# A change to a kernel

A Trainium2 kernel in raw Bass. Each change is traced through the code before it is run; then its result is given, and at the end why.

## The inputs

From the reference program:

~~~python
kernel_name = 'mk_recurrent_d1_jaxref_r4_894da2'
_drawn_inputs = setup_inputs
def setup_inputs(seed: int=0):
    np.random.seed(seed)
    _w = jnp.asarray
    def _L0_attn_setup():
        import jax, jax.numpy as jnp
        import numpy as np
        HIDDEN = 512
        KEY = 512
        EPS = 1e-05
        key = jax.random.key(seed)
        k1, k2, k3 = jax.random.split(key, 3)
        B, S = (4, 512)
        x = jax.random.normal(k1, (B, S, HIDDEN), dtype=jnp.float32)
        bq = 1.0 / np.sqrt(HIDDEN)
        qkv = jax.random.uniform(k2, (HIDDEN, KEY * 3), minval=-bq, maxval=bq, dtype=jnp.float32)
        bo = 1.0 / np.sqrt(KEY)
        o_proj = jax.random.uniform(k3, (KEY, HIDDEN), minval=-bo, maxval=bo, dtype=jnp.float32)
        gamma = jnp.ones((HIDDEN,), dtype=jnp.float32)
        beta = jnp.zeros((HIDDEN,), dtype=jnp.float32)
        return {'x': x, 'qkv': qkv, 'o_proj': o_proj, 'gamma': gamma, 'beta': beta}
    _L0_attn_in = _L0_attn_setup()
    def _L0_ffn_setup():
        import jax, jax.numpy as jnp
        import numpy as np
        from jax import lax
        E = 8
        K = 2
        D = 512
        H = 352
        NS = 2
        B, T = (2, 512)
        EPS = 1e-20
        HS = H * NS
        def _silu(v):
            return v * jax.nn.sigmoid(v)
        key = jax.random.key(seed)
        ks = jax.random.split(key, 8)
        s = 0.02
        return {'x': jax.random.normal(ks[0], (B, T, D), jnp.float32), 'router_w': jax.random.normal(ks[1], (E, D), jnp.float32) * 0.006, 'wg': jax.random.normal(ks[2], (E, D, H), jnp.float32) * s, 'wu': jax.random.normal(ks[3], (E, D, H), jnp.float32) * s, 'wd': jax.random.normal(ks[4], (E, H, D), jnp.float32) * s, 'sg': jax.random.normal(ks[5], (D, HS), jnp.float32) * s, 'su': jax.random.normal(ks[6], (D, HS), jnp.float32) * s, 'sd': jax.random.normal(ks[7], (HS, D), jnp.float32) * s}
    _L0_ffn_in = _L0_ffn_setup()
    _d = {'L0_attn_x': _L0_attn_in['x'], 'L0_attn_qkv': _L0_attn_in['qkv'], 'L0_attn_o_proj': _L0_attn_in['o_proj'], 'L0_attn_gamma': _L0_attn_in['gamma'], 'L0_attn_beta': _L0_attn_in['beta'], 'L0_ffn_router_w': _L0_ffn_in['router_w'], 'L0_ffn_wg': _L0_ffn_in['wg'], 'L0_ffn_wu': _L0_ffn_in['wu'], 'L0_ffn_wd': _L0_ffn_in['wd'], 'L0_ffn_sg': _L0_ffn_in['sg'], 'L0_ffn_su': _L0_ffn_in['su'], 'L0_ffn_sd': _L0_ffn_in['sd']}
    _x0 = _d['L0_attn_x']
    _d['L0_attn_x'] = jax.random.normal(jax.random.fold_in(jax.random.key(seed), 1), (4, 1024, 512), dtype=_x0.dtype)
    del _x0
    return _d
def setup_inputs(seed=0):
    import zlib
    import numpy as np
    out = dict(_drawn_inputs(seed))
    spreads = {'L0_attn_gamma': (1.0, 0.6), 'L0_attn_beta': (0.0, 0.8)}
    factors = {'L0_attn_qkv': 8.0,
     'L0_attn_o_proj': 8.0,
     'L0_ffn_router_w': 4.543,
     'L0_ffn_wg': 3.986,
     'L0_ffn_wu': 3.902,
     'L0_ffn_wd': 3.905}
    for name, (base, spread) in spreads.items():
        noise = np.random.default_rng([zlib.crc32(name.encode()), seed]).standard_normal(out[name].shape)
        drawn = base * np.exp(spread * noise) if base else spread * noise
        out[name] = jnp.asarray(drawn.astype(out[name].dtype))
    for name, factor in factors.items():
        out[name] = (out[name] * factor).astype(out[name].dtype)
    return out
~~~

## The kernel

This version passes the check below. Parts that the changes do not touch are left out, as marked.

~~~python
from contextlib import ExitStack
import concourse.bass as bass
from concourse import mybir
F32, F16 = mybir.dt.float32, mybir.dt.float16
I32, U32 = mybir.dt.int32, mybir.dt.uint32
ALU = mybir.AluOpType
ACT = mybir.ActivationFunctionType
AX = mybir.AxisListType.X
P = 128
S_XN = 64.0
S_W = 256.0
S_H = 16.0
S_QKVO = 64.0
S_FOLD = 16.0
S_Q = 4.0
# ... lines 16 to 18 left out
def mixture_attention_kernel(nc, x, qkv, o_proj, gamma, beta, router_w, wg, wu, wd, sg, su, sd, out):
    B, S, D = x.shape
    E, _, H = wg.shape
    N = B * S
    KC = D // P
    NT = N // P
    HC = -(-H // P)
    HP = HC * P
    HR = H - (HC - 1) * P
    NS = sg.shape[1] // H
    SLOT_TILES = 2 * NT + E - 1
    X_FLAT = x.rearrange("b s d -> (b s) d")
    OUT_FLAT = out.rearrange("b s d -> (b s) d")
    ROW = 2 * D + 16
    xn_rows = nc.dram_tensor("xn_rows", [N, ROW], F16, kind="Internal").ap()
    bias_row = nc.dram_tensor("bias_row", [D], F32, kind="Internal").ap()
# ... lines 35 to 37 left out
    with ExitStack() as ctx:
        def sb(name, shape, dt):
            return ctx.enter_context(nc.sbuf_tensor(name, shape, dt))
        def sem(name):
            return ctx.enter_context(nc.semaphore(name))
        def wait(eng, s, value):
            if not (isinstance(value, int) and value <= 0):
                eng.wait_ge(s, value)
# ... lines 46 to 50 left out
        wide = [ctx.enter_context(nc.psum_tensor(f"pair{i}", [P, 1024], F32)) for i in range(2)]
        banks = [wide[i // 2][:, (i % 2) * 512:(i % 2 + 1) * 512] for i in range(4)]
        banks += [ctx.enter_context(nc.psum_tensor(f"bank{i}", [P, 512], F32)) for i in range(4, 8)]
# ... lines 54 to 65 left out
        bias_v = sb("bias_v", [P, KC], F32)
# ... lines 67 to 98 left out
        w_in, end = carve(0, [E, KC, 2, 2 * H], F16)
        w_down, end = carve(end, [E, HC, 2, D], F16)
# ... lines 101 to 107 left out
        x16, end = carve_ring(end, 2, [ROW], F16)
        xt, end = carve_ring(end, 2, [2, KC, P], F16)
        sbuf, end = carve_ring(end, 2, [H], F32)
        h_parts, end = carve_ring(end, 2, [2, HP], F16)
        ht, end = carve_ring(end, 2, [2, HC, P], F16)
        y_out, end = carve(end, [D], F32)
        xb_at = end
        xb, end = carve_ring(end, 2, [D], F32)
        in_stage_at = end
        in_stage, end = carve_ring(end, 2, [2 * H], F32)
        spare_at = end
        xt_spare, end = carve(end, [2, KC, P], F16)
        xt.append(xt_spare)
        down_stage, end = carve(end, [D], F32)
        spare_end = end
        shared_in, end = carve(end, [NS, KC, 2, 2 * H + E], F16)
        shared_down, end = carve(end, [NS, HC, 2, D], F16)
# ... lines 125 to 130 left out
        DEFERRED = (5, 9, 13, 17, 21, 25)
        USUAL = [n for n in range(NT) if n not in DEFERRED]
        LATE = len(USUAL)
        x_loaded = [sem(f"x_loaded{u}") for u in range(2)]
        fold_stored = sem("fold_stored")
        bias_stored = sem("bias_stored")
# ... lines 137 to 157 left out
        shared_lo = sem("shared_w_lo")
# ... lines 159 to 168 left out
        IN_SPLITS = 2 * NS
        def split_hi(act, n):
            loaded, count, src, target = splits[n]
            act.wait_ge(loaded, count)
            nc.scalar.activation(target(0), src, ACT.Copy, scale=S_W).then_inc(shared_hi, 1)
        def split_lo(dve, n):
            loaded, count, src, target = splits[n]
            dve.wait_ge(shared_hi, n + 1)
            nc.vector.scalar_tensor_tensor(target(1), src, S_W, target(0), ALU.mult, ALU.subtract
                                           ).then_inc(shared_lo, 1)
# ... lines 179 to 183 left out
        def stats(dve, t):
            u = t % 2
            dve.wait_ge(x_loaded[u], (t // 2 + 1) * 16)
            nc.vector.bn_stats(moments[:, u, :], xb[u]).then_inc(stats_step, 1)
            wait_apart(dve, stats_step, 3 * t + 1, norm_consts, NORM_CONSTS)
            nc.vector.bn_aggr(mean_var[:, u, :], moments[:, u, :]).then_inc(stats_step, 1)
            dve.wait_ge(stats_step, 3 * t + 2)
            nc.vector.scalar_tensor_tensor(variances[:, u, :], var_slope[:, :], mean_var[:, u, 1:2], var_floor[:, :],
                                           ALU.mult, ALU.add).then_inc(var_ready, 1)
            nc.vector.tensor_copy(mean[:, t:t + 1], mean_var[:, u, 0:1]).then_inc(stats_step, 1)
# ... lines 194 to 231 left out
        PARTS = ((0, 0), (0, 1), (1, 0))
        def fold_programs():
# ... lines 234 to 262 left out
            ident_ready = sem("ident_ready")
# ... lines 264 to 270 stand in the diff
            affine_kept = sem("affine_kept")
            group_done = sem("fold_group_done")
            hi_done = sem("fold_hi_done")
            lo_done = sem("fold_lo_done")
            small_step = sem("fold_small_step")
            ab_done = sem("ab_done")
            uw_done = sem("uw_done")
            bias_made = sem("bias_made")
# ... lines 279 to 288 stand in the diff
                kind, m, n = groups[g]
                if kind == "turn":
                    return turned[:, m, n], S_QKVO
                if kind == "split_v":
# ... lines 293 to 303 left out
            def sync(sp):
# ... lines 305 to 307 left out
                for i in range(2):
                    rows = slice(i * KC // 2, (i + 1) * KC // 2)
                    sp.dma_start(w_qkv[:, rows, D:2 * D], q_rows[:, rows, D:2 * D]).then_inc(k_loaded[i], 16)
                sp.dma_start(xb[0], X_FLAT[0:P, :]).then_inc(x_loaded[0], 16)
# ... lines 312 to 319 stand in the diff
                    raw, w = ((raw_gate, sg), (raw_up, su))[m]
# ... lines 321 to 324 left out
                for k in range(KC):
                    sp.wait_ge(lo_done, made("split_v", 2, k))
# ... lines 327 to 341 left out
            def store_piece(sp, i):
                if i < 2 * KC:
                    m, n = i // KC, i % KC
# ... lines 345 to 354 stand in the diff
                pool.affine_select(out=ident, in_=ident, compare_op=ALU.not_equal, fill=1.0, base=0,
# ... lines 356 to 373 left out
            def tensor(pe):
# ... lines 375 to 381 left out
                def turn_small():
                    pe.wait_ge(small_loaded, 48)
                    pe.wait_ge(lo_done, made("turn", 1, 1))
                    for c in range(KC):
                        pe.transpose(small[:, c * E:(c + 1) * E], rw[0:E, c * P:(c + 1) * P], ident[0:E, 0:E])
                    pe.transpose(small[:, KC * E:KC * E + 2 * KC], affine_rows[0:2 * KC, :],
                                 ident[0:2 * KC, 0:2 * KC]).then_inc(small_turned, 1)
                def product(m, n):
                    bank = banks[bank_of[on_pe.index(("product", m, n))]]
                    q = m * KC + n
# ... lines 392 to 399 stand in the diff
                        for i, (a, b) in enumerate(PARTS):
                            left, right = ((turned[:, 0, c, a], turned[:, 1, c, b]) if m == 0 else
                                           (v_turned[:, a, c], o_split[:, c, b]))
                            last = pe.matmul(bank[:, :], left[:, n * P:(n + 1) * P], right,
                                             start=(c == 0 and i == 0), stop=(c == KC - 1 and i == 2))
                    last.then_inc(group_done, 1)
                def beta_products():
# ... lines 407 to 416 left out
                def bias_folds():
# ... lines 418 to 427 left out
                    last.then_inc(uw_done, 1)
# ... lines 429 to 434 left out
                for n in range(KC):
# ... lines 436 to 449 stand in the diff
                act.dma_start(affine_rows[KC:2 * KC, :], beta.rearrange("(c p) -> c p", p=P)).then_inc(small_loaded, 16)
                def high(kind, m, n):
                    g = groups.index((kind, m, n))
# ... lines 453 to 459 stand in the diff
                    if (kind, m, n) == ("product", 0, 0):
                        act.wait_ge(affine_kept, 4)
                    nc.scalar.activation(to[:, 0, :], group_source(g), ACT.Copy, scale=scale).then_inc(hi_done, 1)
# ... lines 463 to 470 left out
                for m in range(2):
                    for n in range(KC):
                        high("turn", m, n)
                for k in range(KC):
# ... lines 475 to 496 stand in the diff
                    g = groups.index((kind, m, n))
                    dve.wait_ge(hi_done, g + 1)
                    to, scale = group_target(g)
# ... lines 500 to 506 stand in the diff
                def split_small():
                    dve.wait_ge(affine_kept, 4)
                    v.scalar_tensor_tensor(router_part(1), rw_in, S_W, router_part(0), ALU.mult, ALU.subtract
                                           ).then_inc(small_step, 1)
                    v.tensor_scalar(beta_hi[:, :, 0], affine[:, 1, :], S_AB, None, ALU.mult).then_inc(small_step, 1)
                    dve.wait_ge(small_step, 2)
                    v.scalar_tensor_tensor(beta_hi[:, :, 1], affine[:, 1, :], S_AB, beta_hi[:, :, 0],
                                           ALU.mult, ALU.subtract).then_inc(small_step, 1)
# ... lines 515 to 524 left out
                def keep_bias():
                    dve.wait_ge(uw_done, 2)
                    v.tensor_reduce(uw.rearrange("p a c -> p (a c)"),
                                    small[:, uw_at:uw_at + 4 * KC].rearrange("p (n s) -> p n s", s=2),
                                    AX, ALU.add).then_inc(small_step, 1)
                    dve.wait_ge(small_step, 8)
                    v.scalar_tensor_tensor(bias_q[:, :], uw[:, 0, :], S_Q / (S_AB * S_QKVO),
# ... lines 532 to 568 stand in the diff
                    for bank, col, width in ((g_bank, 0, g_width), (u_bank, u_at, H)):
                        last = pe.matmul(bank[:, 0:width], xt[:, a, c, :], weights(c, b, col, width),
                                         start=(c == 0 and i == 0), stop=(c == KC - 1 and i == 2))
            return last
        def down(pe, ht, weights, bank, start, stop):
            for c in range(HC):
                for i, (a, b) in enumerate(PARTS):
                    last = pe.matmul(bank[:, :], ht[:, a, c, :], weights(c, b),
# ... lines 577 to 587 left out
        QT = S // P
# ... lines 589 to 607 left out
        def make_gates(dve):
# ... lines 609 to 617 left out
            gate_link(dve, v.tensor_tensor(gate[:, 1, :], g2, z, ALU.mult))
# ... lines 619 to 625 stand in the diff
            rank_bank, count_bank, token_bank = banks[5], banks[7], banks[5]
# ... lines 627 to 647 left out
            def routed_in(s):
                return range(USUAL[s] + 1, USUAL[s + 1] + 1) if s + 1 < LATE else ()
            def normal_in(s):
                return routed_in(s + 1)
# ... lines 652 to 656 left out
            def in_chunks(s):
                if s not in FULL:
                    return ()
                i, n = FULL.index(s), len(FULL)
                return range(i * E * KC // n, (i + 1) * E * KC // n)
            def down_chunks(s):
                return (s,) if s < E * HC else ()
# ... lines 664 to 669 left out
            W = SLOT_TILES
            RING = 3
# ... lines 672 to 859 left out
            with nc.Block() as block:
                @block.sync
                def _(sp):
# ... lines 863 to 937 left out
                    for s in range(NT):
# ... lines 939 to 953 left out
# ... lines 954 to 959 stand in the diff
# ... lines 960 to 1046 left out
                @block.tensor
# ... lines 1048 to 1053 stand in the diff
                            for i, (a, b) in enumerate(PARTS):
                                last = pe.matmul(logit_bank[d % 2][:, 0:E], xt[t % 3][:, a, c, :],
                                                 router_part(b)[:, c, :],
                                                 start=(c == 0 and i == 0), stop=(c == KC - 1 and i == 2))
                        last.then_inc(late_logits_done, 1)
# ... lines 1059 to 1096 left out
                    for s in range(NT):
                        for b in range(2):
# ... lines 1099 to 1101 left out
                            if s == 0:
                                fold_banks_free(pe, b)
                                pe.wait_ge(shared_lo, 2 * (b + 1))
                            unit_in(n, b)
                            if s > 0:
                                if s == 1:
# ... lines 1108 to 1113 stand in the diff
                                        late_router(DEFERRED.index(t))
# ... lines 1115 to 1152 left out
                def _(act):
                    def x_high(t):
                        u = t % 2
                        act.wait_ge(xn_ready, t + 1)
                        act.wait_ge(xn_stored[u], t // 2 * 16)
                        act.wait_ge(x_turned[(t - 2) % 3], ((t - 2) // 3 + 1) * 16)
                        keep_x_high(u)
                    def silu(n, b):
                        act.wait_ge(gu_done, n + 1)
                        wait(act, h_lo, n - 1)
                        t = (USUAL + list(DEFERRED))[n // 2]
                        nc.scalar.activation(sbuf[b], g_banks[b][:, 0:H], ACT.Silu,
                                             scale=unit[:, t, 0:1]).then_inc(silu_done, 1)
                    def h_high(n, b):
                        act.wait_ge(h_ready, n + 1)
                        wait(act, h_turned[b], n // 2 * 16)
                        nc.scalar.copy(h_parts[b][:, 0, 0:H], sbuf[b]).then_inc(h_hi, 1)
                    def in_high(i):
                        if i == 26:
                            act.wait_ge(fold_stored, 2 * KC * 16)
                        act.wait_ge(in_loaded[i % 2], (i // 2 + 1) * 32)
                        nc.scalar.activation(w_in_part(i, 0), in_stage[i % 2], ACT.Copy, scale=S_W).then_inc(in_hi, 1)
                    def down_high(i):
                        act.wait_ge(down_loaded, (i + 1) * 16)
                        nc.scalar.activation(w_down_part(i, 0), down_stage[0:down_rows(i % HC), :], ACT.Copy,
                                             scale=S_W).then_inc(down_hi, 1)
                    def y_copy(t):
# ... lines 1180 to 1194 stand in the diff
                            nc.scalar.activation(e2, g2, ACT.Exp).then_inc(exp_done, 1)
# ... lines 1196 to 1203 stand in the diff
                            x_high(t)
# ... lines 1205 to 1215 stand in the diff
                            act.wait_ge(h_turned[u], NT * 16)
                        else:
                            wait(act, slot_h_turned[u], k * 16)
                        nc.scalar.copy(h_parts[u][:, 0, 0:H], sbuf[u]).then_inc(slot_h_hi, 1)
# ... lines 1220 to 1247 left out
                def _(dve):
                    v = nc.vector
                    def hidden(n, b):
                        dve.wait_ge(silu_done, n + 1)
                        t = (USUAL + list(DEFERRED))[n // 2]
                        v.scalar_tensor_tensor(sbuf[b], u_banks[b][:, 0:H], unit[:, t, 1:2], sbuf[b],
                                               ALU.mult, ALU.mult).then_inc(h_ready, 1)
                    def h_low(n, b):
                        dve.wait_ge(h_hi, n + 1)
                        v.tensor_tensor(h_parts[b][:, 1, 0:H], sbuf[b], h_parts[b][:, 0, 0:H], ALU.subtract
                                        ).then_inc(h_lo, 1)
                    def in_low(i):
                        dve.wait_ge(in_hi, i + 1)
                        v.scalar_tensor_tensor(w_in_part(i, 1), in_stage[i % 2], S_W, w_in_part(i, 0),
                                               ALU.mult, ALU.subtract).then_inc(in_lo, 1)
                    def down_low(i):
                        dve.wait_ge(down_hi, i + 1)
                        v.scalar_tensor_tensor(w_down_part(i, 1), down_stage[0:down_rows(i % HC), :], S_W,
                                               w_down_part(i, 0), ALU.mult, ALU.subtract).then_inc(down_lo, 1)
                    def keep_logits(s):
                        t = USUAL[s]
                        v.tensor_scalar(logits[:, t, :], g_banks[0][:, H:H + E], unit[:, t, 0:1], None, ALU.mult
                                        ).then_inc(logits_kept, 1)
                    def keep_late_logits(d):
                        t = DEFERRED[d]
# ... lines 1273 to 1286 stand in the diff
                        for t in normal_in(s)[1:]:
                            stats(dve, t)
# ... lines 1289 to 1297 stand in the diff
                            down_low(i)
                        routing(dve, s, 0)
                        hidden(2 * s + 1, 1)
# ... lines 1301 to 1309 stand in the diff
                        v.scalar_tensor_tensor(sbuf[u], u_banks[u][:, 0:H], slot_unit[u][:, 1:2], sbuf[u],
# ... lines 1311 to 1320 left out
        def stage4():
# ... lines 1322 to 1327 left out
            G_GROUP, G_STEP = {6: 0, 9: 1, 12: 2}, {0: 3, 1: 4, 3: 5, 5: 6, 7: 7}
# ... lines 1329 to 1359 left out
            s_shifted = sem("s_shifted")
# ... lines 1361 to 1370 left out
            pv_done = sem("pv_done")
# ... lines 1372 to 1379 left out
            g_made = sem("g_made")
            xn_made = sem("xn_made")
            inv_ready = sem("inv_ready")
            s_made = sem("s_made")
# ... lines 1384 to 1389 stand in the diff
                return t // QT * QT + tile_of(t)
# ... lines 1391 to 1399 left out
            with nc.Block() as block:
                @block.sync
                def _(sp):
# ... lines 1403 to 1422 left out
                    def pass_on(t):
                        store_tile(t)
                        if t + X_AHEAD < NT:
                            load_x(t + X_AHEAD)
# ... lines 1427 to 1442 left out
                    for b in range(B):
                        early_part(b)
                        for n in range(QT):
# ... lines 1446 to 1451 left out
                            if n > 2:
# ... lines 1453 to 1461 stand in the diff
                    pool.wait_ge(causal_zeroed, 1)
                    pool.affine_select(out=causal, in_=causal, compare_op=ALU.is_ge, fill=-3e38, base=0,
                                       pattern=[[-1, P]], channel_multiplier=1).then_inc(causal_ready, 1)
                    def gather(t):
                        u = t % 2
                        for n in range(2):
                            wait(pool, y_loaded[n][u], t // 2 * 16)
# ... lines 1469 to 1486 left out
                        pool.tensor_tensor(c["res", u], c["s", t % S_AHEAD], c["x", t % X_AHEAD], ALU.add).then_inc(res_ready, 1)
# ... lines 1488 to 1491 left out
                    for b in range(B):
# ... lines 1493 to 1497 left out
                        for n in range(QT):
                            if n in BEGIN_STEP:
# ... lines 1500 to 1506 stand in the diff
                    def project(b, g_):
# ... lines 1508 to 1510 left out
                        if 2 <= g_ < 6:
                            wait(pe, exp_done, b * QT - 1 + (g_ - 2) // 2)
# ... lines 1513 to 1544 left out
                    def weigh(t):
                        i = tile_of(t)
                        pe.wait_ge(p_turned[t % 3], (t // 3 + 1) * 32)
                        wait(pe, s_made, t - 1)
                        if t % QT == 0:
                            pe.wait_ge(proj_lo, (t // QT + 1) * PG)
                        for k in range(i + 1):
                            for n, (a, r) in enumerate(PARTS):
# ... lines 1553 to 1558 stand in the diff
                            project(b, g_)
                            if g_ in WEIGH_GROUP and b > 0:
                                weigh(b * QT + WEIGH_GROUP[g_])
                            if g_ == PG - 2:
                                scores(b * QT)
                        for n in range(QT):
# ... lines 1565 to 1567 left out
                            if n + 1 == QT and b + 1 < B:
                                continue
# ... lines 1570 to 1576 stand in the diff
                        is_v, h, n = proj_group(g_)
# ... lines 1578 to 1581 left out
                        else:
                            wait(act, proj_lo, b * PG + z_free(g_))
# ... lines 1584 to 1607 left out
                    def end(t):
                        u = t % 2
                        act.wait_ge(f_ready, t + 1)
                        wait(act, g_made, t - 1)
                        nc.scalar.activation(c["th", u], c["f", u], ACT.Tanh, scale=0.5).then_inc(tanh_done, 1)
# ... lines 1613 to 1646 left out
                def _(dve):
# ... lines 1648 to 1671 left out
                    def end(t):
                        dve.wait_ge(tanh_done, t + 1)
                        wait(dve, o_made, t - QT + 1)
                        v.scalar_tensor_tensor(g[:, t % QT, :], c["th", t % 2], 1.0, c["f", t % 2], ALU.add, ALU.mult
                                               ).then_inc(g_made, 1)
                    def combine_first(t):
                        u, row = t % 2, c["s", t % S_AHEAD]
                        dve.wait_ge(exp_done, t + 1)
                        v.reciprocal(c["inv", u], sums[:, t % 4:t % 4 + 1]).then_inc(inv_ready, 1)
                        dve.wait_ge(xn_made, t + 1)
                        v.tensor_tensor(row, row, bias_rows, ALU.add).then_inc(s_shifted, 1)
                    def combine(t):
                        u, row = t % 2, c["s", t % S_AHEAD]
                        dve.wait_ge(inv_ready, t + 1)
                        dve.wait_ge(s_shifted, t + 1)
                        dve.wait_ge(pv_done, t + 1)
                        v.scalar_tensor_tensor(row, pv_banks[u][:, :], c["inv", u][:, 0:1], row,
                                               ALU.mult, ALU.add).then_inc(s_made, 1)
                        dve.wait_ge(g_made, t + 1)
# ... lines 1691 to 1696 stand in the diff
                            if g_ == PG - 1:
# ... lines 1698 to 1705 left out
                            if g_ in G_GROUP:
                                end(b * QT + G_GROUP[g_])
                        for n in range(QT):
# ... lines 1709 to 1725 stand in the diff
        'L0_ffn_wg', 'L0_ffn_wu', 'L0_ffn_wd', 'L0_ffn_sg', 'L0_ffn_su', 'L0_ffn_sd']
# ... lines 1727 to 1745 left out
~~~

## The check

Each version is built for the chip and then run in the instruction-level simulator with its race detector on. The run must end, and the outputs must be finite and agree with the reference within bounds. A version can fail by a data race, a semaphore race, a deadlock, NaN or inf, wrong values, a read of memory that it has not written, or a refusal by the build. The simulator fills memory that was never written with NaN and refuses most reads of bytes that still belong to an earlier tile.

## Change 1, to the kernel above

~~~diff
--- before.py
+++ after.py
@@ -264,7 +264,8 @@
             q_loaded = [sem(f"q_loaded{n}") for n in range(KC)]
             k_loaded = [sem(f"k_loaded{i}") for i in range(2)]
             v_loaded = [sem(f"v_loaded{i}") for i in range(2)]
-            rest_loaded = sem("o_beta_loaded")
+            beta_loaded = sem("beta_loaded")
+            o_loaded = sem("o_loaded")
             small_loaded = sem("small_loaded")
             small_turned = sem("small_turned")
             v_moved = [sem(f"v_moved{i}") for i in range(2)]
@@ -279,10 +280,10 @@
             turns = [("turn", m, n) for m in range(2) for n in range(KC)]
             products = [("product", m, n) for m in range(2) for n in range(KC)]
             on_pe = turns + products
-            groups = (turns + [("split_v", 2, k) for k in range(KC)] + products[:1]
-                      + [("split_o", 0, k) for k in range(KC)] + products[1:5] + products[7:] + products[5:7])
-            bank_of = list(range(2 * KC)) + [4, 0, 1, 2, 6, 7, 4, 3]
-            rows_before = (0, 1, 2, 3, 0, 0, 0, 4)
+            groups = (turns + [("split_v", 2, k) for k in range(KC)] + products[:2]
+                      + [("split_o", 0, k) for k in range(KC)] + products[2:])
+            bank_of = list(range(2 * KC)) + [4, 6, 7, 0, 1, 4, 6, 7]
+            rows_before = (0, 0, 0, 1, 2, 0, 0, 0)
             def made(kind, m, n):
                 return groups.index((kind, m, n)) + 1
             def group_target(g):
@@ -312,8 +313,8 @@
                 for i in range(2):
                     rows = slice(i * KC // 2, (i + 1) * KC // 2)
                     sp.dma_start(w_qkv[:, rows, 2 * D:3 * D], q_rows[:, rows, 2 * D:3 * D]).then_inc(v_loaded[i], 16)
-                sp.dma_start(beta_rows, beta.partition_broadcast(P)).then_inc(rest_loaded, 16)
-                sp.dma_start(w_o, o_proj.rearrange("(c p) n -> p c n", p=P)).then_inc(rest_loaded, 16)
+                sp.dma_start(beta_rows, beta.partition_broadcast(P)).then_inc(beta_loaded, 16)
+                sp.dma_start(w_o, o_proj.rearrange("(c p) n -> p c n", p=P)).then_inc(o_loaded, 16)
                 sp.dma_start(xb[1], X_FLAT[P:2 * P, :]).then_inc(x_loaded[1], 16)
                 def load_in(n):
                     b, m = n // 2, n % 2
@@ -345,10 +346,9 @@
                     sp.wait_ge(lo_done, made("product", m, n))
                     sp.dma_start(folded[:, i * 2 * D:(i + 1) * 2 * D],
                                  fold[:, m, n].rearrange("p s d -> p (s d)")).then_inc(fold_stored, 16)
-                elif i == 2 * KC:
-                    sp.wait_ge(bias_made, 2)
-                    sp.dma_start(bias_row.rearrange("(c p) -> p c", p=P), bias_v[:, :],
-                                 allow_slow_non_contiguous=True).then_inc(bias_stored, 16)
+            def store_bias(sp):
+                bias_row_kept(sp)
+                sp.dma_start(bias_row.rearrange("(c p) -> c p", p=P), affine_rows[0:KC, :]).then_inc(bias_stored, 16)
             def gpsimd(pool):
                 pool.memset(ident, 0.0).then_inc(zeroed, 1)
                 pool.wait_ge(zeroed, 1)
@@ -392,8 +392,8 @@
                     if m == 1:
                         pe.wait_ge(v_moved[n // 2], 32)
                     wait(pe, ab_done, rows_before[q])
-                    if q == 6:
-                        pe.wait_ge(lo_done, made("product", 0, 0))
+                    if q >= 5:
+                        pe.wait_ge(lo_done, made("product", 0, q - 5))
                     for c in range(KC):
                         if n == 0:
                             pe.wait_ge(lo_done, made("turn", 1, c) if m == 0 else made("split_o", 0, c))
@@ -436,14 +436,23 @@
                     product(0, n)
                     if n == 0:
                         turn_small()
+                beta_products()
                 for n in range(KC):
                     if n == KC - 1:
                         bias_folds()
                     product(1, n)
-                    if n == 0:
-                        beta_products()
             def banks_free(pe, b):
-                pe.wait_ge(lo_done, (made("product", 0, 2), made("product", 1, 3), made("product", 1, 2))[b])
+                pe.wait_ge(lo_done, (made("product", 0, 3), made("product", 1, 0), made("product", 1, 3))[b])
+                if b < 2:
+                    pe.wait_ge(ab_done, b + 3)
+            def turn_bias(pe):
+                pe.wait_ge(bias_made, 2)
+                pe.transpose(small[0:KC, 0:P], bias_v[:, :], ident).then_inc(group_done, 1)
+            def keep_bias_row(act):
+                act.wait_ge(group_done, len(on_pe) + 1)
+                nc.scalar.copy(affine_rows[0:KC, :], small[0:KC, 0:P]).then_inc(hi_done, 1)
+            def bias_row_kept(eng):
+                eng.wait_ge(hi_done, len(groups) + 1)
             def scalar(act):
                 act.dma_start(rw[0:E, :], router_w).then_inc(small_loaded, 16)
                 act.dma_start(affine_rows[0:KC, :], gamma.rearrange("(c p) -> c p", p=P)).then_inc(small_loaded, 16)
@@ -453,7 +462,7 @@
                     if kind == "split_v":
                         act.wait_ge(v_loaded[n // 2], 16)
                     elif kind == "split_o":
-                        act.wait_ge(rest_loaded, 32)
+                        act.wait_ge(o_loaded, 16)
                     else:
                         act.wait_ge(group_done, on_pe.index(groups[g]) + 1)
                     to, scale = group_target(g)
@@ -475,22 +484,23 @@
                     high("split_v", 2, k)
                 keep_small()
                 high("product", 0, 0)
+                high("product", 0, 1)
                 for k in range(KC):
                     high("split_o", 0, k)
                 act.wait_ge(xn_ready, 1)
                 keep_x_high(0)
-                for n in range(1, KC):
-                    high("product", 0, n)
+                high("product", 0, 2)
+                split_hi(act, 0)
+                high("product", 0, 3)
                 high("product", 1, 0)
-                split_hi(act, 0)
                 split_hi(act, 1)
+                high("product", 1, 1)
                 act.wait_ge(xn_ready, 2)
                 keep_x_high(1)
                 split_hi(act, 2)
+                high("product", 1, 2)
                 split_hi(act, 3)
                 high("product", 1, 3)
-                high("product", 1, 1)
-                high("product", 1, 2)
             def vector(dve):
                 v = nc.vector
                 def low(kind, m, n):
@@ -500,7 +510,7 @@
                     v.scalar_tensor_tensor(to[:, 1, :], group_source(g), scale, to[:, 0, :],
                                            ALU.mult, ALU.subtract).then_inc(lo_done, 1)
                 def beta_row(n):
-                    dve.wait_ge(rest_loaded, 32)
+                    dve.wait_ge(beta_loaded, 16)
                     wait(dve, ab_done, n)
                     v.tensor_tensor_reduce(weighed, banks[n][:, :], beta_rows, S_AB, 0.0, ALU.mult, ALU.add,
                                            accum_out=ab[:, 0, n:n + 1]).then_inc(ab_done, 1)
@@ -532,37 +542,39 @@
                                            affine[:, 0, :], ALU.mult, ALU.mult).then_inc(bias_made, 1)
                     v.tensor_scalar(bias_v[:, :], uw[:, 1, :], S_Q / (S_AB * S_QKVO), None, ALU.mult
                                     ).then_inc(bias_made, 1)
-                for m in range(2):
-                    for n in range(KC):
-                        low("turn", m, n)
-                beta_row(0)
+                for n in range(KC):
+                    low("turn", 0, n)
                 stats(dve, 0)
-                beta_row(1)
+                for n in range(KC):
+                    low("turn", 1, n)
                 for k in range(KC):
                     low("split_v", 2, k)
-                split_small()
-                beta_row(2)
                 normalise(dve, 0)
                 low("product", 0, 0)
+                split_small()
+                beta_row(0)
+                beta_row(1)
+                low("product", 0, 1)
                 for k in range(KC):
                     low("split_o", 0, k)
+                low("product", 0, 2)
+                beta_row(2)
+                low("product", 0, 3)
                 beta_row(3)
-                low("product", 0, 1)
-                low("product", 0, 2)
+                split_ab()
                 stats(dve, 1)
-                low("product", 0, 3)
-                split_ab()
+                split_lo(dve, 0)
                 low("product", 1, 0)
-                split_lo(dve, 0)
+                split_lo(dve, 1)
                 normalise(dve, 1)
-                split_lo(dve, 1)
+                low("product", 1, 1)
                 split_lo(dve, 2)
+                low("product", 1, 2)
                 split_lo(dve, 3)
                 low("product", 1, 3)
-                low("product", 1, 1)
-                low("product", 1, 2)
                 keep_bias()
-            return sync, store_piece, gpsimd, tensor, banks_free, scalar, vector
+            return (sync, store_piece, store_bias, gpsimd, tensor, banks_free, turn_bias, scalar, keep_bias_row, bias_row_kept,
+                    vector)
         def gate_up(pe, xt, weights, g_bank, u_bank, g_width=H, u_at=H):
             for c in range(KC):
                 for i, (a, b) in enumerate(PARTS):
@@ -619,7 +631,8 @@
             gate_link(dve, v.tensor_scalar(rstd[:, :], kept[:, :, 0], S_Q, None, ALU.mult))
             v.scalar_tensor_tensor(shift[:, :], mean[:, :], -1.0, rstd[:, :], ALU.mult, ALU.mult).then_inc(gates_made, 1)
         def expert_stages(fold):
-            fold_sync, store_fold, fold_gpsimd, fold_tensor, fold_banks_free, fold_scalar, fold_vector = fold
+            (fold_sync, store_fold, store_bias, fold_gpsimd, fold_tensor, fold_banks_free, turn_bias, fold_scalar, keep_bias_row,
+             bias_row_kept, fold_vector) = fold
             assert NT == KC * E and KC == 4 and HC == 3 and NS == 2
             g_banks, u_banks = (banks[0], banks[2]), (banks[1], banks[3])
             y_bank, logit_bank = (banks[4], banks[6]), (banks[5], banks[7])
@@ -954,6 +967,8 @@
                         turn_h(2 * s)
                         if s % 2 == 1:
                             store_fold(sp, s // 2)
+                        if s == 4:
+                            store_bias(sp)
                         for i in in_chunks(s + 1)[:1]:
                             load_in(i)
                     turn_slot_x(1)
@@ -1048,6 +1063,8 @@
                 def _(pe):
                     def late_router(d):
                         t = DEFERRED[d]
+                        if d == 0:
+                            bias_row_kept(pe)
                         pe.wait_ge(x_turned[t % 3], (t // 3 + 1) * 16)
                         wait(pe, late_logits_kept, d - 1)
                         for c in range(KC):
@@ -1108,6 +1125,8 @@
                                     fold_banks_free(pe, 2)
                                     pe.wait_ge(shared_lo, IN_SPLITS + 2 * (b + 1))
                                 unit_down(n - 2, b)
+                            if n == 2:
+                                turn_bias(pe)
                             if b == 1:
                                 for t in routed_in(s):
                                     if t in DEFERRED:
@@ -1180,15 +1199,31 @@
                         act.wait_ge(y_done, 2 * t + 2)
                         wait(act, y_stored, t * 16)
                         nc.scalar.activation(y_out, y_bank[t % 2][:, :], ACT.Copy, scale=Y_SCALE).then_inc(y_ready, 1)
+                    def first_step():
+                        silu(0, 0)
+                        h_high(0, 0)
+                        for i in in_chunks(0):
+                            in_high(i)
+                        silu(1, 1)
+                        split_hi(act, IN_SPLITS)
+                        split_hi(act, IN_SPLITS + 1)
+                        for t in normal_in(0):
+                            x_high(t)
+                        h_high(1, 1)
+                        split_hi(act, IN_SPLITS + 2)
+                        split_hi(act, IN_SPLITS + 3)
+                        act.wait_ge(shared_lo, IN_SPLITS)
+                        for i in down_chunks(0):
+                            down_high(i)
                     fold_scalar(act)
                     for s in range(NT):
+                        if s == 0:
+                            first_step()
+                            continue
                         silu(2 * s, 0)
                         for i in in_chunks(s)[:1]:
                             in_high(i)
                         h_high(2 * s, 0)
-                        if s == 0:
-                            split_hi(act, IN_SPLITS)
-                            split_hi(act, IN_SPLITS + 1)
                         if s == ROUTING + 3:
                             act.wait_ge(exp_asked, 2)
                             nc.scalar.activation(rest, rest, ACT.Exp).then_inc(exp_done, 1)
@@ -1196,8 +1231,6 @@
                         for t in normal_in(s)[:1]:
                             x_high(t)
                         for i in down_chunks(s):
-                            if s == 0:
-                                act.wait_ge(shared_lo, IN_SPLITS)
                             down_high(i)
                         silu(2 * s + 1, 1)
                         for t in normal_in(s)[1:]:
@@ -1205,11 +1238,9 @@
                         for i in in_chunks(s)[1:]:
                             in_high(i)
                         h_high(2 * s + 1, 1)
-                        if s == 0:
-                            split_hi(act, IN_SPLITS + 2)
-                            split_hi(act, IN_SPLITS + 3)
-                        if s > 0:
-                            y_copy(s - 1)
+                        y_copy(s - 1)
+                        if s == 2:
+                            keep_bias_row(act)
                     def slot_h_high(j, u, k):
                         act.wait_ge(slot_h_ready, j + 1)
                         if early(j, 2):
@@ -1273,14 +1304,34 @@
                         dve.wait_ge(late_logits_done, d + 1)
                         v.tensor_scalar(logits[:, t, :], logit_bank[d % 2][:, 0:E], unit[:, t, 0:1], None, ALU.mult
                                         ).then_inc(late_logits_kept, 1)
+                    def first_step():
+                        for t in normal_in(0):
+                            stats(dve, t)
+                        hidden(0, 0)
+                        keep_logits(0)
+                        h_low(0, 0)
+                        for i in in_chunks(0):
+                            in_low(i)
+                        for t in normal_in(0):
+                            normalise(dve, t)
+                        hidden(1, 1)
+                        split_lo(dve, IN_SPLITS)
+                        split_lo(dve, IN_SPLITS + 1)
+                        h_low(1, 1)
+                        split_lo(dve, IN_SPLITS + 2)
+                        split_lo(dve, IN_SPLITS + 3)
+                        for i in down_chunks(0):
+                            down_low(i)
                     fold_vector(dve)
                     for s in range(NT):
+                        if s == 0:
+                            first_step()
+                            continue
                         for t in normal_in(s)[:1]:
                             stats(dve, t)
-                        if s > 0:
-                            for t in routed_in(s - 1):
-                                if t in DEFERRED:
-                                    keep_late_logits(DEFERRED.index(t))
+                        for t in routed_in(s - 1):
+                            if t in DEFERRED:
+                                keep_late_logits(DEFERRED.index(t))
                         hidden(2 * s, 0)
                         if s < LATE:
                             keep_logits(s)
@@ -1289,9 +1340,6 @@
                         for i in in_chunks(s)[:1]:
                             in_low(i)
                         h_low(2 * s, 0)
-                        if s == 0:
-                            split_lo(dve, IN_SPLITS)
-                            split_lo(dve, IN_SPLITS + 1)
                         for t in normal_in(s):
                             normalise(dve, t)
                         for i in down_chunks(s):
@@ -1301,9 +1349,6 @@
                         for i in in_chunks(s)[1:]:
                             in_low(i)
                         h_low(2 * s + 1, 1)
-                        if s == 0:
-                            split_lo(dve, IN_SPLITS + 2)
-                            split_lo(dve, IN_SPLITS + 3)
                         routing(dve, s, 1)
                     def slot_tile(j, u, k, last):
                         dve.wait_ge(slot_silu_done, j + 1)
@@ -1384,6 +1429,9 @@
             o_made = sem("o_made")
             res_ready = sem("res_ready")
             res_stored = [sem("res_stored0"), sem("res_stored1")]
+            last_added = sem("last_added")
+            halves = [slice(n * D // 2, (n + 1) * D // 2) for n in range(2)]
+            last_banks = pv_banks[(NT - 1) % 2], proj_banks[0]
             def tile_of(t):
                 return (ORDER if t < (B - 1) * QT else LAST_ORDER)[t % QT]
             def place(t):
@@ -1453,9 +1501,12 @@
                                 pass_on(t - 3)
                     pass_on(NT - 3)
                     pass_on(NT - 2)
-                    pass_on(NT - 1)
-                    for u in range(2):
-                        sp.wait_ge(res_stored[u], NT // 2 * 16)
+                    r, u = place(NT - 1) * P, (NT - 1) % 2
+                    for n, cols in enumerate(halves):
+                        sp.wait_ge(last_added, n + 1)
+                        sp.dma_start(OUT_FLAT[r:r + P, cols], c["res", u][:, cols]).then_inc(res_stored[u], 16)
+                    sp.wait_ge(res_stored[1 - u], NT // 2 * 16)
+                    sp.wait_ge(res_stored[u], (NT // 2 + 1) * 16)
                 @block.gpsimd
                 def _(pool):
                     pool.memset(causal, 0.0).then_inc(causal_zeroed, 1)
@@ -1500,7 +1551,7 @@
                                 mix(b * QT + BEGIN_STEP[n])
                             if n > 2:
                                 finish(b * QT + n - 3)
-                    for t in range(NT - 3, NT):
+                    for t in range(NT - 3, NT - 1):
                         finish(t)
                 @block.tensor
                 def _(pe):
@@ -1553,6 +1604,16 @@
                                 last = pe.matmul(pv_banks[t % 2][:, :], c["pt", t % 3][:, a * (i + 1) + k, :], vs[:, k, r, :],
                                                  start=(k == 0 and n == 0), stop=(k == i and n == 2))
                         last.then_inc(pv_done, 1)
+                    def weigh_last(t):
+                        i = tile_of(t)
+                        pe.wait_ge(p_turned[t % 3], (t // 3 + 1) * 32)
+                        wait(pe, s_made, t - 1)
+                        for cols, bank in zip(halves, last_banks):
+                            for k in range(i + 1):
+                                for n, (a, r) in enumerate(PARTS):
+                                    last = pe.matmul(bank[:, cols], c["pt", t % 3][:, a * (i + 1) + k, :],
+                                                     vs[:, k, r, cols], start=(k == 0 and n == 0), stop=(k == i and n == 2))
+                            last.then_inc(pv_done, 1)
                     pe.wait_ge(fold_loaded, QT * 16)
                     for b in range(B):
                         for g_ in range(PG):
@@ -1570,7 +1631,7 @@
                             if n > 1:
                                 weigh(t - 2)
                     weigh(NT - 2)
-                    weigh(NT - 1)
+                    weigh_last(NT - 1)
                 @block.scalar
                 def _(act):
                     def proj_high(b, g_):
@@ -1691,6 +1752,22 @@
                         dve.wait_ge(s_made, t + 1)
                         v.scalar_tensor_tensor(row, row, 0.5 / S_Q, g[:, t % QT, :], ALU.mult, ALU.mult
                                                ).then_inc(o_made, 1)
+                    def combine_last(t):
+                        u, row, res, x_row = t % 2, c["s", t % S_AHEAD], c["res", t % 2], c["x", t % X_AHEAD]
+                        dve.wait_ge(inv_ready, t + 1)
+                        dve.wait_ge(s_shifted, t + 1)
+                        dve.wait_ge(g_made, t + 1)
+                        dve.wait_ge(x_loaded[t % X_AHEAD], (t // X_AHEAD + 1) * 16)
+                        dve.wait_ge(res_stored[u], t // 2 * 16)
+                        for n, cols in enumerate(halves):
+                            dve.wait_ge(pv_done, t + n + 1)
+                            v.scalar_tensor_tensor(row[:, cols], last_banks[n][:, cols], c["inv", u][:, 0:1], row[:, cols],
+                                                   ALU.mult, ALU.add).then_inc(s_made, 1)
+                            dve.wait_ge(s_made, t + n + 1)
+                            v.scalar_tensor_tensor(row[:, cols], row[:, cols], 0.5 / S_Q, g[:, t % QT, cols], ALU.mult, ALU.mult
+                                                   ).then_inc(o_made, 1)
+                            dve.wait_ge(o_made, t + n + 1)
+                            v.tensor_tensor(res[:, cols], row[:, cols], x_row[:, cols], ALU.add).then_inc(last_added, 1)
                     dve.wait_ge(bias_loaded, 16)
                     for b in range(B):
                         for g_ in range(PG):
@@ -1709,17 +1786,23 @@
                             t = b * QT + n
                             if n > 0:
                                 soften(t)
+                            if t == NT - 1:
+                                combine(t - 4)
                             if n > 2:
                                 combine_first(t - 3)
                             if n > 0:
                                 p_low(t)
-                            if n > 2:
+                            if n > 2 and t != NT - 2:
                                 combine(t - 3)
-                            if n in G_STEP:
+                            if n in G_STEP and t != NT - 1:
                                 end(b * QT + G_STEP[n])
-                    for t in range(NT - 3, NT):
-                        combine_first(t)
-                        combine(t)
+                    combine_first(NT - 3)
+                    combine(NT - 3)
+                    end(NT - 1)
+                    combine_first(NT - 2)
+                    combine(NT - 2)
+                    combine_first(NT - 1)
+                    combine_last(NT - 1)
         expert_stages(fold_programs())
         stage4()
 _INS = ['L0_attn_x', 'L0_attn_qkv', 'L0_attn_o_proj', 'L0_attn_gamma', 'L0_attn_beta', 'L0_ffn_router_w',
~~~

### Trace

**Step 1. The diff in order.**
1. `rest_loaded` becomes `beta_loaded` and `o_loaded`.
2. `groups`, `bank_of` and `rows_before` are reordered.
3. The two DMAs take the two new semaphores.
4. The bias store moves from `store_piece(8)` to `store_bias`, which reads `affine_rows[0:KC]`.
5. The `q == 6` wait becomes `q >= 5`.
6. `beta_products` moves ahead of product(1,0). `banks_free` changes. `turn_bias`, `keep_bias_row` and `bias_row_kept` are new, using bank `small`, `group_done` and `hi_done`.
7. The fold orders on ScalarE and VectorE change.
8. In the expert stage there is a `store_bias` at s=4, a wait in `late_router(0)`, a `turn_bias` at n=2, a `first_step` on two engines and `keep_bias_row` at s=2.
9. In stage 4 the last tile is split into halves: `weigh_last`, `combine_last`, `last_added`, `res_stored` counts, and reordered `combine`/`end` calls.

**Step 2. Group numbers.** The turns make 1..8 and split_v makes 9..12. p00=13 and p01=14, split_o makes 15..18, then p02=19, p03=20, p10=21, p11=22, p12=23, p13=24. ScalarE issues the turns, split_v, p00, p01, split_o, p02, p03, p10, p11, p12, p13. VectorE issues its lows in the same sequence. `hi_done` g+1 and `lo_done` g+1 therefore match on every group.

**Step 3. Does any product overwrite a bank still being read?**
- p00 uses bank 4 and waits `made("turn",1,0)`=5 before its first matmul. By c=3 it has waited 8, which covers p01 on bank 6 and p02 on bank 7.
- p03 uses bank 0, whose last reader is `beta_row(0)`. `rows_before[3]`=1 covers it.
- p10 uses bank 1, and `rows_before[4]`=2 covers `beta_row(1)`.
- p11 on bank 4 waits `lo_done` for p00, p12 on bank 6 for p01, and p13 on bank 7 for p02. With q-5 = 0, 1, 2 each matches its bank. ScalarE's read precedes, since each low waits its high.

**Step 4. Does `banks_free` cover banks 0 to 3?** For b=0, `g_banks[0]` is bank 0 and `u_banks[0]` is bank 1. The wait is `made("product",0,3)`=20, yet bank 1 holds p10, made at 21. This looks short by one. The next line on the tensor queue is `pe.wait_ge(shared_lo, 2 * (b + 1))`, that is 2, before `unit_in`. VectorE's order is `split_lo(dve, 0)`, `low("product", 1, 0)`, `split_lo(dve, 1)`. The second `shared_lo` increment comes from an instruction behind the p10 low. The Trainium skill's PSUM page calls the VectorE queue strict FIFO, and every counted wait on `lo_done` already needs completions in that order. Bank 1 is therefore free.

For b=1, banks 2 and 3 are last read by `beta_row(2)` and `beta_row(3)`, and the wait is `ab_done` 4. For b=2 the wait is p13=24, the last product, covering banks 4, 6 and 7. Whether `beta_products` also increments `ab_done` is left out. The printed increments are VectorE's only.

**Step 5. Can the fold deadlock?** VectorE runs the turn lows, split_v, `normalise(0)`, p00, `split_small`, `beta_row` 0 and 1, p01, split_o, p02, `beta_row(2)`, p03, `beta_row(3)`, `split_ab`.
- `split_small` needs `affine_kept` 4, from ScalarE's `keep_small` ahead of high p00. That needs `turn_small`, issued right after p00. It is reachable.
- The p03 matmul needs only `ab_done` 1, posted before the p01 low.
- If `split_ab` depends on `beta_products`, that now sits right after p03, with nothing from p10 in front of it.
- ScalarE reaches `xn_ready` 1 after its split_o highs, and VectorE posted it before low p00.
- p10 needs split_o lows 15..18, which come before `split_ab`.

No cycle appears.

**Step 6. Does `beta_products` lose a wait it had from p10?** It ran behind p10's waits on `split_o` and `v_moved[0]`. Its body is left out. If it reads `beta_hi`, p03's wait for `ab_done` 1, ahead of it on the same queue, covers that: it comes from `beta_row(0)`, which follows `split_small` on VectorE; `split_small` follows all split_v lows on VectorE. Use of anything later cannot be read from the page. `bias_folds` still runs behind p10, so `o_split` is complete there.

**Step 7. The bias transpose.** `turn_bias` runs at n=2 (s=1, b=0) after `bias_made` 2, so `keep_bias` has finished reading `small`. The input is `bias_v` [128,4] F32 and the output is [4,128] in PSUM, a legal transpose shape. `turn_small` waits turn(1,1), which suggests `small` is bank 5. `group_done` stood at 16, so the transpose makes 17 and ScalarE waits `len(on_pe) + 1` = 17. `hi_done` goes 24 to 25, and both readers wait 25.

Bank 5 is next used by `late_router(0)`, DEFERRED tile 5, at s=4 since `routed_in(4)` is range(5,7). Its wait is `bias_row_kept(pe)`. Row c of `affine_rows` is column c of `bias_v`, and "(c p) -> c p" lands at the same DRAM places as before. `store_piece(8)` no longer fires, so `bias_stored` still gets one 16. ScalarE's copy at s=2 follows `y_copy(1)`, which needs units 2 and 3 and `y_stored` 16, so the waits at s=4 can be met.

The lines placing `affine_rows` and `ident` are left out. Later reuse of those bytes is not visible.

**Step 8. `first_step`.** `normal_in(0)` is `routed_in(1)`={2}. ScalarE runs silu 0, h_high 0, in_high, silu 1, splits 4 and 5, x_high 2, h_high 1, splits 6 and 7. VectorE runs stats 2, hidden 0, logits, h_low 0, in_low, normalise 2, hidden 1, lo 4 and 5, h_low 1, lo 6 and 7. `shared_hi` goes up in n order. silu 1 needs `shared_lo` 4, posted by the fold. `x_high(2)` needs `xn_ready` 3, posted before hidden 1, whose silu is already issued. `down_high(0)` keeps its `shared_lo` 4 wait. `routing(dve, 0, ...)` is dropped; whether it did anything at s=0 is left out, and the early steps lack routed logits. No fault shows.

**Step 9. Stage 4 order.** At t=30 `combine(27)` is skipped. At t=31 the order is soften 31, combine 27, combine_first 28, p_low, combine 28. The tail is first 29, combine 29, end 31, first 30, combine 30, first 31, combine_last. Each tile is combined once. PE's `weigh(29)` waits `s_made` 28, from combine 27. Could soften 31 need that? Score issue for 31 is left out, but `weigh(28)` waits only `s_made` 27, which is done. `end(31)` waits `tanh_done` 32, and ScalarE needs `g_made` 30, already posted. `combine(30)` needs `g_made` 31, unaffected by the move.

**Step 10. The last tile.** `weigh_last` waits `s_made` 30, so combine 29 has left `pv_banks[1]`. For `proj_banks[0]`, tile 24's `weigh` waited `proj_lo` 4*PG on the same queue, so all lows are done. The groups that wait `exp_done` are 2..5, so bank 0 of the projection is apparently not a score bank. `pv_done` becomes 32 then 33, against waits t+n+1 = 32, 33. `s_made` and `o_made` match likewise. The two halves are in different banks, so VectorE reads one while TensorE fills the other.

`res[1]` is written after `res_stored[1]` 15*16=240, the stores of tiles 1..29. The final count is 240+32=272 = 17*16, and the other slot reaches 256. Pool stops at tile 30, so `res_ready` 32 is awaited by nobody printed. `combine_last` waits `x_loaded` itself and `s_shifted` 32.

**Step 11. Weighing.** No printed line gives a fault. The riskiest new access is unit 0's matmul into bank 1, closed by `pe.wait_ge(shared_lo, 2 * (b + 1))` behind VectorE's order. What remains is unseen placement of `affine_rows` and `ident`, and possible byte reuse behind the reordered fold. The forecast is a pass.

Verdict before the run: it passes the check (chance of passing: 77 in 100).

### Result

The version passed the check. It also gave the right result on a Trainium2 chip.

## Why change 1 passed

A near version failed with a data race:

~~~text
PsumBankConflict: PSUM bank conflict (core 0): DVE READ(bank5) and the earlier PE WRITE(bank5) both use PSUM bank 5, partitions 0-31, and nothing orders them: the earlier instruction is PE instruction #6630 and engine DVE is only synchronized with PE instructions through #6609.
Prior Instruction I-11367 :  PE Matmult out=[dt.float32@bank5_set+256:[[512, 128], [1, 256]]] in=[dt.float16@arena_set+22784:[[104112, 128], [1, 256]], dt.float16@arena_set+28288:[[104112, 128], [1, 128]]] start_tensor_calc=False stop_tensor_calc=True tile_size=(128, 128) tile_position=(0, 0)  update:S[pv_done]++1
[cut]
~~~

From that version to this one:

~~~diff
--- before.py
+++ after.py
@@ -1432,4 +1432,5 @@
             last_added = sem("last_added")
             halves = [slice(n * D // 2, (n + 1) * D // 2) for n in range(2)]
+            last_banks = pv_banks[(NT - 1) % 2], proj_banks[0]
             def tile_of(t):
                 return (ORDER if t < (B - 1) * QT else LAST_ORDER)[t % QT]
@@ -1608,8 +1609,8 @@
                         pe.wait_ge(p_turned[t % 3], (t // 3 + 1) * 32)
                         wait(pe, s_made, t - 1)
-                        for cols in halves:
+                        for cols, bank in zip(halves, last_banks):
                             for k in range(i + 1):
                                 for n, (a, r) in enumerate(PARTS):
-                                    last = pe.matmul(pv_banks[t % 2][:, cols], c["pt", t % 3][:, a * (i + 1) + k, :],
+                                    last = pe.matmul(bank[:, cols], c["pt", t % 3][:, a * (i + 1) + k, :],
                                                      vs[:, k, r, cols], start=(k == 0 and n == 0), stop=(k == i and n == 2))
                             last.then_inc(pv_done, 1)
@@ -1761,5 +1762,5 @@
                         for n, cols in enumerate(halves):
                             dve.wait_ge(pv_done, t + n + 1)
-                            v.scalar_tensor_tensor(row[:, cols], pv_banks[u][:, cols], c["inv", u][:, 0:1], row[:, cols],
+                            v.scalar_tensor_tensor(row[:, cols], last_banks[n][:, cols], c["inv", u][:, 0:1], row[:, cols],
                                                    ALU.mult, ALU.add).then_inc(s_made, 1)
                             dve.wait_ge(s_made, t + n + 1)
~~~

The place where the near version broke is the last tile's two-half split. VectorE starts on the first half at `dve.wait_ge(pv_done, t + n + 1)`, value 32, while TensorE is still accumulating the second half, which raises `pv_done` to 33.

The near version kept both halves in `pv_banks[t % 2]`. Its message shows that nothing orders VectorE's read after TensorE's write in that bank. A matmul writing 256 columns at `bank5_set+256`, updating `pv_done`, is PE #6630, while DVE is synchronized only through #6609. The gap of 21 equals 3·(i+1) for i = 6, so #6609 is likely the last first-half matmul. The DVE reader is not printed; it is likely the n = 0 `scalar_tensor_tensor`. Disjoint columns do not help. The rule is stated by the message and by the Trainium skill's PSUM page: two engines must not access one bank and quadrant together, whatever the addresses.

Here `last_banks = pv_banks[(NT - 1) % 2], proj_banks[0]` sends the halves to two banks, with `zip(halves, last_banks)` writing and `last_banks[n]` reading. Reusing `pv_banks[1]` is guarded by `wait(pe, s_made, t - 1)`, value 30, reached by combine 29. For `proj_banks[0]`, tile 24's `weigh` already waited for `proj_lo` at 4·PG. The definitions of both bank lists are left out. The previous kernel was protected by one whole-tile group with one increment before the read.

The trace in hindsight. Step 10 decided it: "The two halves are in different banks, so VectorE reads one while TensorE fills the other", which is what separates this version from the near one. Step 11 ranked bank 1 in the expert stage as riskiest, while the near run failed at the last tile's bank.

Left-out lines or a guess carried step 4 (`beta_products` and `ab_done`), step 6 (its body), step 7 (`small` as bank 5, placement of `affine_rows` and `ident`), step 8 (`routing`), step 9 (score issue for tile 31) and step 10 ("apparently not a score bank"). The simulator pass leaves no failure from these in the run, and the chip gave the right result.

To carry over. When one accumulated PSUM output is split into column halves so that VectorE reads one while TensorE writes the other, check that the halves are in different banks, and that each borrowed bank's last reader is awaited before the first matmul.
